# A change to a kernel

A Trainium2 kernel in raw Bass. Each change is traced through the code before it is run; then its result is given, and at the end why.

## The inputs

From the reference program:

~~~python
kernel_name = 'mk_decoder_postln_d1_seqx_r8_c48b53'
~~~

The reference program's inputs, by name, type and shape:

~~~text
x: float32 [64, 64, 256]
ctx_2048: float32 [64, 64, 256]
itok_BxS_0_1023: int32 [64, 64]
L0_attn_Wq: float32 [256, 2048]
L0_attn_Wk: float32 [256, 2048]
L0_attn_Wv: float32 [256, 2048]
L0_attn_Wproj: float32 [2048, 256]
L0_attn_q_rms_w: float32 [128]
L0_attn_k_rms_w: float32 [128]
L0_attn_subln_w: float32 [128]
L0_xattn_W_kvc: float32 [256, 64]
L0_xattn_W_dq: float32 [256, 96]
L0_xattn_W_uq: float32 [96, 2048]
L0_xattn_W_qr: float32 [96, 1024]
L0_xattn_W_uk: float32 [64, 2048]
L0_xattn_W_kr: float32 [64, 64]
L0_xattn_W_uv: float32 [64, 2048]
L0_xattn_W_o: float32 [2048, 256]
L0_ffn_w_gate: float32 [1024, 256]
L0_ffn_w_up: float32 [1024, 256]
L0_ffn_w_down: float32 [256, 1024]
~~~

## The kernel

This version passes the check below. Parts that the changes do not touch are left out, as marked.

~~~python
import concourse.bass as bass
from concourse import mybir
from concourse.alu_op_type import AluOpType as ALU
from contextlib import ExitStack
F32 = mybir.dt.float32
BF16 = mybir.dt.bfloat16
F16 = mybir.dt.float16
I32 = mybir.dt.int32
ACT = mybir.ActivationFunctionType
AX = mybir.AxisListType.X
P = 128
B, T, C = 64, 64, 256
TOK = B * T
H, D = 16, 128
CC = C // P
TILE = 512
NT = TOK // TILE
PB = TILE // P
HT = TILE // 2
NB = TOK // P
BT = TILE // T
KVC, QC, R = 64, 96, 64
HP = H // 2
# ... lines 24 to 26 left out
SCALE = (D + R) ** -0.5
# ... lines 28 to 34 left out
def wait(eng, sem, count):
    if not isinstance(count, int) or count > 0:
        eng.wait_ge(sem, count)
# ... lines 38 to 61 left out
        def sb(name, shape, dt, where=ctx):
            return where.enter_context(nc.sbuf_tensor(name, shape, dt))
# ... lines 64 to 75 left out
def self_attention(nc, a, X, norm, ident, eps_col, late, sem, sb, part):
# ... lines 77 to 84 left out
    q_sq, k_sq, y_sq = sb("q_sq", [P, TILE], F32), sb("k_sq", [P, TILE], F32), sb("y_sq", [P, TILE], F32)
    q_sql, k_sql, y_sql = sb("q_sql", [P, TILE], BF16), sb("k_sql", [P, TILE], BF16), sb("y_sql", [P, TILE], BF16)
    q, ql = sb("q", [P, 2, TILE], F32), sb("ql", [P, 2, TILE], BF16)
    kh, kl = sb("k_hi", [P, 2, TILE], BF16), sb("k_lo", [P, 2, TILE], BF16)
    rk = sb("rk", [P, 2, HT], F32)
    y, yl = sb("y", [P, TILE], F32), sb("yl", [P, TILE], BF16)
    v, vl = sb("v", [P, 4, TILE], F32), sb("vl", [P, 4, TILE], BF16)
# ... lines 92 to 96 left out
    def ps(name, n=TILE):
        return part.enter_context(nc.psum_tensor(name, [P, n], F32))
    qkssP, kP, svP, qyssP = ps("qkssP"), ps("kP"), ps("svP"), ps("qyssP")
    pyP, projP = ps("pyP", 2 * TILE), ps("projP", PB * C)
# ... lines 101 to 104 left out
    s_q, s_k, s_v, s_s, s_pt, s_y, s_proj = (sem("a_" + n) for n in ("q", "k", "v", "s", "pt", "y", "proj"))
# ... lines 106 to 123 left out
    with nc.Block() as block:
        @block.sync
        def _(sp):
            xsrc = a["xT"].rearrange("(c p) t -> p c t", p=P)
            def load_x(i):
                sp.dma_start(x_stage[:, i % 2], xsrc[:, :, i * TILE:(i + 1) * TILE]).then_inc(s_xld[i % 2], 16)
            def load_w(h):
                sp.dma_start(w_stage[:, :], a["wqkvp"][h * P:(h + 1) * P, :] if isinstance(h, int)
# ... lines 132 to 134 left out
            for k, n in enumerate(("q_rms_w", "k_rms_w", "subln_w")):
                sp.dma_start(qkw[:, k:k + 1], a["L0_attn_" + n].rearrange("(p o) -> p o", o=1)).then_inc(s_const, 16)
            sp.dma_start(ident[:, :], a["ident"]).then_inc(s_const, 16)
            load_x(1)
            sp.dma_start(bias[:, :, :], a["bias"].rearrange("p (h n) -> p h n", h=H)).then_inc(s_biasld, 16)
            sp.wait_ge(s_wlo, 2)
            load_w(1)
            sp.wait_ge(s_xlo, 1)
            load_x(2)
            sp.dma_start(X[:, :, :], a["x"].rearrange("(n p) c -> p n c", p=P)).then_inc(s_xtok, 16)
            for i in range(3, NT):
                sp.wait_ge(s_xlo, i - 1)
                load_x(i)
            for dst, src, signal in late["loads"]:
                sp.dma_start(dst, src).then_inc(signal, 16)
            csrc = a["ctxT"].rearrange("(c p) t -> p c t", p=P)
            for i in range(2):
                sp.wait_ge(s_xlo, NT - 1 + i)
                sp.dma_start(x_stage[:, i % 2], csrc[:, :, i * TILE:(i + 1) * TILE]).then_inc(late["s_ctx"][i % 2], 16)
            with sp.Fori(2, H) as h:
                sp.wait_ge(s_wlo, 2 * h)
                load_w(h)
        @block.tensor
        def _(pe):
# ... lines 159 to 171 left out
            def slot(g, j, n, has):
                t, parity = j % NT, j // NT % 2
                tok = slice(t * TILE, (t + 1) * TILE)
                if has(0):
# ... lines 176 to 185 left out
                    for b in range(PB):
                        for c in range(CC):
                            for i, (u, z) in enumerate(PASSES):
                                last = nc.tensor.matmul(svP[:, b * D:(b + 1) * D],
                                                        xT[:, u, c, t * TILE + b * P:t * TILE + (b + 1) * P], weight(parity, z, 2, c),
# ... lines 191 to 223 left out
                if has(1):
# ... lines 225 to 236 left out
                    last.then_inc(s_s, 1)
                if has(2):
# ... lines 239 to 242 left out
                    for m in range(PB // 2):
                        for p in range(2):
                            d = slice((2 * p + m) * D, (2 * p + m + 1) * D)
                            col = slice(m * P + p * T, m * P + (p + 1) * T)
                            for k, (u, z) in enumerate(PASSES):
                                for half in range(2):
                                    rows = slice(half * T, (half + 1) * T)
                                    v_part = high(v[:, s, :], rows, d.start, d.stop) if u == 0 else vl[rows, s, d]
                                    last = nc.tensor.matmul(pyP[:, half * TILE + col.start:half * TILE + col.stop], v_part, p_parts[z][rows, col],
# ... lines 252 to 257 left out
        def _(act):
            def high_x(i):
                act.wait_ge(s_xld[i % 2], 16 * (i // 2 + 1))
                nc.scalar.activation(xT[:, 0, :, i * TILE:(i + 1) * TILE], x_stage[:, i % 2], ACT.Copy).then_inc(s_xhi, 1)
# ... lines 262 to 266 left out
            def slot(g, j, n, has):
# ... lines 268 to 288 left out
                if has(0):
# ... lines 290 to 292 left out
                    wait(act, s_s, n - 1)
# ... lines 294 to 306 left out
                if has(0):
                    wait(act, s_s, n - 1)
# ... lines 309 to 326 left out
        def _(dve):
            def low_x(i):
                dve.wait_ge(s_xhi, i + 1)
                nc.vector.tensor_tensor(xT[:, 1, :, i * TILE:(i + 1) * TILE], x_stage[:, i % 2], xT[:, 0, :, i * TILE:(i + 1) * TILE],
# ... lines 331 to 339 left out
            def low_weights(k):
                qr, qrl, stage = late["qr"], late["qrl"], late["x_stage"]
                half = H * R // 2
# ... lines 343 to 354 left out
            def slot(g, j, n, has):
                if has(2):
# ... lines 357 to 359 left out
                    wait(dve, s_s, n - 1)
# ... lines 361 to 365 left out
                    for b in range(PB):
                        last = nc.vector.scalar_tensor_tensor(scores[:, b, :], svP[:, b * T:(b + 1) * T], r[:, b:b + 1], row, ALU.mult, ALU.add)
# ... lines 368 to 370 left out
                if has(4):
# ... lines 372 to 377 left out
                    for b in range(PB):
                        acc = X[:, jj * PB + b, :]
                        last = nc.vector.scalar_tensor_tensor(acc, projP[:, b * C:(b + 1) * C], r[:, PB + b:PB + b + 1], acc, ALU.mult, ALU.add)
# ... lines 381 to 393 left out
                if has(1) or has(3):
# ... lines 395 to 401 left out
                    nc.vector.scalar_tensor_tensor(mean_sq[:, cols], qyssP[:, cols], 1.0 / D, eps_qy[:, (j - 3) % 2, cols],
                                                   ALU.mult, ALU.add).then_inc(s_mean, 1)
# ... lines 404 to 410 left out
                if has(0):
                    s = j % 2
                    wait(dve, s_ke, n + 1)
                    wait(dve, s_s, n - 1)
# ... lines 415 to 438 left out
        def _(pool):
            def low_part(dst, src):
                return nc.gpsimd.tensor_tensor(dst[:, :], src[:, :], high(src, slice(None), 0, TILE), ALU.subtract)
# ... lines 442 to 454 left out
            def slot(g, j, n, has):
# ... lines 456 to 462 left out
                if has(0):
# ... lines 464 to 470 left out
                    wait(pool, s_s, n - 1)
# ... lines 472 to 483 left out
class Norm:
# ... lines 485 to 492 left out
    def moments(self, dve):
        nc, stats, mean, gap, var = self.nc, self.stats, self.mean, self.gap, self.var
        dve.wait_ge(self.s_stats, NB)
        nc.vector.tensor_tensor(mean[:, :], stats[:, :, 1], stats[:, :, 4], ALU.add).then_inc(self.s_small, 1)
        nc.vector.tensor_tensor(gap[:, :], stats[:, :, 1], stats[:, :, 4], ALU.subtract).then_inc(self.s_small, 1)
        nc.vector.tensor_tensor(var[:, :], stats[:, :, 2], stats[:, :, 5], ALU.add).then_inc(self.s_small, 1)
# ... lines 499 to 502 left out
        nc.vector.scalar_tensor_tensor(var[:, :], var[:, :], 1.0 / C, gap[:, :], ALU.mult, ALU.add).then_inc(self.s_small, 1)
# ... lines 504 to 517 left out
def cross_weights(a, sem, sb):
    x_stage = sb("x_stage", [P, 2, CC, TILE], F32)
# ... lines 520 to 524 left out
    qr, qrl = sb("qr", [P, H * R], F32), sb("qrl", [P, H * R], BF16)
    dql, kvl = sb("dql", [P, CC, QC], BF16), sb("kvl", [P, CC, KVC], BF16)
    low_ctx = sb("low_ctx", [P, CC, TILE], BF16)
    dqf, kvf, wkr = sb("dqf", [P, CC, QC], F32), sb("kvf", [P, CC, KVC], F32), sb("wkr", [KVC, 2 * R], F32)
# ... lines 529 to 534 left out
    loads = [(keys[:, :], a["keys"], s_seg), (seg[0:T, :], a["segT"], s_seg), (seg[T:P, :], a["segT"], s_seg),
             (dqf[:, :, :], by_rows("L0_xattn_W_dq"), s_w), (kvf[:, :, :], by_rows("L0_xattn_W_kvc"), s_w),
             (wkr[:, :], a["wkr"], s_w), (tabs[:, :, :], a["rope"].rearrange("p (k t) -> p k t", k=3), s_w),
             (uqT[:, :, :], by_rows("uqT"), s_w), (ukT, by_rows("ukT"), s_w), (uvT, by_rows("uvT"), s_w),
             (wo, by_rows("L0_xattn_W_o"), s_w), (qr[0:QC, :], a["qr"], s_w)]
    return {"x_stage": x_stage, "s_ctx": [sem("l_ctx0"), sem("l_ctx1")], "okv": okv, "wo": wo, "ukT": ukT, "uvT": uvT, "uqT": uqT, "qr": qr, "qrl": qrl, "dql": dql, "kvl": kvl, "low_ctx": low_ctx, "dqf": dqf, "kvf": kvf, "wkr": wkr,
            "tabs": tabs, "mask": mask, "s_mask": sem("l_mask"), "seg": seg, "segf": segf, "keys": keys, "loads": loads,
            "s_weights": s_w, "weights": 9 * 16, "s_seg": s_seg, "s_segf": sem("l_segf"), "s_square": sem("l_square"), "s_ffn": sem("l_ffn"), "s_abs": sem("l_abs"), "w_sums": sb("w_sums", [P, 3], F32)}
def start_cross(nc, a, norm, ident, late, sem, own, kept):
    X, eps_col = norm.X, norm.eps_col
    wo, uqT, ukT, uvT, dqf, dql, kvf, kvl, wkr, tabs, stage, low_ctx = (late[n] for n in (
        "wo", "uqT", "ukT", "uvT", "dqf", "dql", "kvf", "kvl", "wkr", "tabs", "x_stage", "low_ctx"))
    WQ, WB, qcf, qcl, kf, kl, KVf, KVl, xf, xl, turned, moved = (kept[n] for n in (
        "WQ", "WB", "qcf", "qcl", "kf", "kl", "KVf", "KVl", "xf", "xl", "turned_k", "moved_k"))
    def ps(name, n=TILE):
        return own.enter_context(nc.psum_tensor(name, [P, n], F32))
    kvP, krP, tkP, qcP = ps("kvP"), ps("krP"), ps("tkP"), ps("qcP")
    xtP = [ps("xtP0"), ps("xtP1")]
    foldP = [ps("fold0"), ps("fold1")]
    s_kv, s_kr, s_tk, s_qc, s_xt, s_fold = (sem("p_" + n) for n in ("kv", "kr", "tk", "qc", "xt", "fold"))
    s_kf, s_KV, s_xf, s_qcf, s_fhi = (sem("p_" + n) for n in ("kf", "KV", "xf", "qcf", "fhi"))
    s_turn, s_moved, s_kadd, s_norm, s_flo, s_zero, s_xl = (sem("p_" + n) for n in ("turn", "moved", "kadd", "norm", "flo", "zero", "xl"))
    GA, GB = TILE // (2 * KVC), TILE // C
    folds = [("A", i) for i in range(HP // GA)] + [("B", i) for i in range(HP // GB)]
    def fold_dst(k, z):
        kind, i = folds[k]
        return WQ[0:QC, z, i * GA:(i + 1) * GA, :] if kind == "A" else WB[:, z, i * GB:(i + 1) * GB]
    def fold_src(k):
        kind, i = folds[k]
        return (foldP[k % 2][0:QC, :].rearrange("p (g n) -> p g n", g=GA) if kind == "A"
                else foldP[k % 2][:, :].rearrange("p (g n) -> p g n", g=GB))
    with nc.Block() as block:
        @block.sync
        def _(sp):
            sp.wait_ge(s_turn, 1)
            sp.dma_start(moved[0:R, :], turned[R:P, :]).then_inc(s_moved, 16)
        @block.tensor
        def _(pe):
            def fold(k):
                kind, i = folds[k]
                wait(pe, s_flo, k - 1)
                for f in range(2 * (GA if kind == "A" else GB)):
                    if kind == "A":
                        h = 2 * GA * i + f
                        last = nc.tensor.matmul(foldP[k % 2][0:QC, f * KVC:(f + 1) * KVC], uqT[:, h, :], ukT[:, h, :], start=True, stop=True)
                    else:
                        h, rows = 2 * GB * i + f, KVC * (f % 2)
                        last = nc.tensor.matmul(foldP[k % 2][rows:rows + KVC, f // 2 * C:(f // 2 + 1) * C], uvT[:, h, :], wo[:, h, :], start=True, stop=True)
                last.then_inc(s_fold, 1)
            pe.wait_ge(late["s_weights"], late["weights"])
            kv_product(nc, kvP, late, 0).then_inc(s_kv, 1)
            fold(0)
            fold(1)
            pe.wait_ge(s_kf, 1)
            nc.tensor.matmul(krP[:, :], wkr[:, :], kf[0:KVC, 0, :], start=True, stop=True).then_inc(s_kr, 1)
            for b in range(PB):
                last = nc.tensor.transpose(tkP[:, b * KVC:(b + 1) * KVC], kf[0:KVC, 0, b * P:(b + 1) * P], ident[0:KVC, 0:KVC])
            last.then_inc(s_tk, 1)
            fold(2)
            pe.wait_ge(s_norm, 1)
            for c in range(CC):
                for b in range(PB):
                    last = nc.tensor.transpose(xtP[c][:, b * P:(b + 1) * P], X[:, b, c * P:(c + 1) * P], ident[:, :])
                last.then_inc(s_xt, 1)
# ... lines 599 to 604 left out
        def _(act):
# ... lines 606 to 613 left out
            kv_copy(nc, kf[:, 0, :], kvP).then_inc(s_kf, 1)
# ... lines 615 to 625 left out
            fold_high(3)
            act.wait_ge(s_qc, 1)
            nc.scalar.activation(qcf[0:QC, 0, :], qcP[0:QC, :], ACT.Copy).then_inc(s_qcf, 1)
            fold_high(4)
            fold_high(5)
            act.wait_ge(norm.s_shift, 1)
            for b in range(PB, 2 * PB):
                norm.by_scalar(b)
        @block.vector
        def _(dve):
            def fold_low(k):
                dve.wait_ge(s_fhi, k + 1)
                nc.vector.tensor_tensor(fold_dst(k, 1), fold_src(k), fold_dst(k, 0), ALU.subtract).then_inc(s_flo, 1)
            norm.moments(dve)
            dve.wait_ge(norm.s_rstd, 1)
            for b in range(PB):
                last = norm.by_vector(b)
            last.then_inc(s_norm, 1)
            norm.shifts(dve)
            nc.vector.memset(kept["ones"][:, :], 1.0)
            nc.vector.memset(kept["magic"][:, :], MAGIC)
            fold_low(0)
            fold_low(1)
            dve.wait_ge(s_kr, 1)
            nc.vector.tensor_tensor(turned[:, :].rearrange("p (b t) -> p b t", t=T), krP[:, :].rearrange("p (b t) -> p b t", t=T),
                                    tabs[:, 2, :].unsqueeze(1).to_broadcast([P, BT, T]), ALU.mult).then_inc(s_turn, 1)
            fold_low(2)
            dve.wait_ge(s_moved, 16)
            dve.wait_ge(s_turn, 1)
            nc.vector.tensor_tensor(kf[R:P, 0, :], turned[0:R, :], moved[0:R, :], ALU.add).then_inc(s_kadd, 1)
            for k in range(3, len(folds)):
                fold_low(k)
        @block.gpsimd
        def _(pool):
            nc.gpsimd.memset(WQ[QC:P].rearrange("p z g n -> p (z g n)").bitcast(F32), 0.0).then_inc(s_zero, 1)
            pool.wait_ge(s_zero, 1)
            nc.gpsimd.memset(KVf[0:T, :, :, KVC:P], 0.0).then_inc(s_zero, 1)
            pool.wait_ge(s_zero, 2)
            nc.gpsimd.memset(KVf[T:P, :, :, 0:KVC], 0.0).then_inc(s_zero, 1)
            pool.wait_ge(s_zero, 3)
            nc.gpsimd.memset(qcf[QC:P], 0.0).then_inc(s_zero, 1)
            pool.wait_ge(s_zero, 4)
            pool.wait_ge(s_KV, 1)
            low_of(nc.gpsimd, KVl[:, 0], KVf[:, 0].rearrange("p b n -> p (b n)"))
            for c in range(CC):
                pool.wait_ge(s_xf, c + 1)
                low_of(nc.gpsimd, xl[:, c, :], xf[:, c, :]).then_inc(s_xl, 1)
            pool.wait_ge(s_kadd, 1)
            low_of(nc.gpsimd, kl[:, 0, :], kf[:, 0, :])
            pool.wait_ge(s_qcf, 1)
            low_of(nc.gpsimd, qcl[:, 0, :], qcf[:, 0, :])
            pool.wait_ge(s_flo, len(folds))
def high_part(ap):
    return ap.bitcast(BF16)[:, 1::2]
def low_of(eng, dst, src):
    return eng.tensor_tensor(dst, src, high_part(src), ALU.subtract)
def kv_product(nc, dst, late, tile):
    last = None
    for c in range(CC):
        w, x = (high_part(late["kvf"][:, c, :]), late["kvl"][:, c, :]), (high_part(late["x_stage"][:, tile % 2, c, :]), late["low_ctx"][:, c, :])
        for i, (u, z) in enumerate(PASSES):
            for half in range(2):
                last = nc.tensor.matmul(dst[half * KVC:(half + 1) * KVC, 0:HT], w[u], x[z][:, half * HT:(half + 1) * HT],
                                        start=(c == 0 and i == 0), stop=(c == CC - 1 and i == 2))
    return last
def kv_copy(nc, dst, src):
    for half in range(2):
        last = nc.scalar.activation(dst[0:KVC, half * HT:(half + 1) * HT], src[half * KVC:(half + 1) * KVC, 0:HT], ACT.Copy)
    return last
def qc_product(nc, dst, late, xf, xl):
    last = None
    for c in range(CC):
        w, x = (high_part(late["dqf"][:, c, :]), late["dql"][:, c, :]), (high_part(xf[:, c, :]), xl[:, c, :])
        for i, (u, z) in enumerate(PASSES):
            last = nc.tensor.matmul(dst[0:QC, :], w[u], x[z], start=(c == 0 and i == 0), stop=(c == CC - 1 and i == 2))
    return last
def cross_attention(nc, a, X, norm, ident, late, ffn, sem, sb, part):
    kept = {"WQ": sb("WQ", [P, 2, HP, P], BF16), "WB": sb("WB", [P, 2, HP, C], BF16),
            "qcf": sb("qcf", [P, 2, TILE], F32), "qcl": sb("qcl", [P, 2, TILE], BF16),
            "kf": sb("kf", [P, 2, TILE], F32), "kl": sb("kl", [P, 2, TILE], BF16),
            "KVf": sb("KVf", [P, 2, PB, P], F32), "KVl": sb("KVl", [P, 2, TILE], BF16),
            "xf": sb("xf", [P, CC, TILE], F32), "xl": sb("xl", [P, CC, TILE], BF16),
            "turned_k": sb("turned_k", [P, TILE], F32), "moved_k": sb("moved_k", [R, TILE], F32),
            "identb": sb("identb", [P, P], BF16), "ones": sb("onesf", [P, P], F32), "magic": ffn["magic"], "identh": ffn["identh"]}
    WQ, WB, qcf, qcl, kf, kl, KVf, KVl, xf, xl, turned_k, moved_k, identb = (kept[n] for n in (
        "WQ", "WB", "qcf", "qcl", "kf", "kl", "KVf", "KVl", "xf", "xl", "turned_k", "moved_k", "identb"))
    with ExitStack() as own:
        start_cross(nc, a, norm, ident, late, sem, own, kept)
    tabs, mask, qr, qrl, stage, low_ctx, wkr = (late[n] for n in ("tabs", "mask", "qr", "qrl", "x_stage", "low_ctx", "wkr"))
    xqT, xsc, wsc = ffn["xqT"], ffn["xsc"], ffn["wsc"]
    qh = sb("qh", [P, 3, BT, 2, T], F32)
    qhl = sb("qhl", [P, 3, BT * 2 * T], BF16)
    turn, turned = sb("x_turn", [P, 2, TILE], F32), sb("x_turned", [P, 2, TILE], F32)
    probs = sb("x_probs", [P, 3, PB, 2, T], F32)
    pth, ptl = sb("x_pth", [P, 2, TILE], BF16), sb("x_ptl", [P, 2, TILE], BF16)
    ntop, total, inv = sb("x_ntop", [P, BT], F32), sb("x_total", [P, BT], F32), sb("x_inv", [P, BT], F32)
    oA, oB = sb("oA", [P, 2, 2, HT], F32), sb("oB", [P, 2, TILE], F32)
    spare = late["uqT"][:, :, :].rearrange("p h n -> p (h n)")
    xs = spare[:, 0:PB * C].rearrange("p (b c) -> p b c", b=PB)
    oBl = spare[:, PB * C:PB * C + TILE].bitcast(BF16).rearrange("p (s n) -> p s n", s=2)
    stats2, shift2 = sb("ln2_stats", [P, NB, 6], F32), sb("ln2_shift", [P, NB], F32)
    s_shift2 = sem("q_shift")
    moments, rstd2, xinv = sb("ln2_moments", [P, NB, 2], F32), sb("ln2_rstd", [P, NB], F32), sb("xinv", [P, NB], F32)
    winv = sb("winv", [P, 3], F32)
    def ps(name, n=TILE):
        return part.enter_context(nc.psum_tensor(name, [P, n], F32))
    latP, ropeP = ps("xlatP"), [ps("xropeP0"), ps("xropeP1")]
    sP, ptP, oP = ps("xsP"), ps("xptP"), ps("xoP")
    projP = ps("xprojP", PB * C)
    s_latP, s_ropeP, s_s, s_pt, s_o, s_proj, s_step = (sem("c_" + n) for n in ("latP", "ropeP", "s", "pt", "o", "proj", "step"))
    s_lat, s_turn, s_cos, s_qh, s_ql, s_top, s_exp, s_inv, s_norm = (sem("c_" + n) for n in (
        "lat", "turn", "cos", "qh", "ql", "top", "exp", "inv", "norm"))
    s_pth, s_ptl, s_oe, s_ol, s_acc = (sem("c_" + n) for n in ("pth", "ptl", "oe", "ol", "acc"))
    s_swap, s_ot = [sem("c_swap0"), sem("c_swap1")], [sem("c_ot0"), sem("c_ot1")]
    s_out, s_kturn, s_kadd, s_kmoved, s_ln1 = (sem("c_" + n) for n in ("out", "kturn", "kadd", "kmoved", "ln1"))
# ... lines 741 to 744 left out
    N = NT * HP
    S_AT, NORM_AT, T_AT, PTL_AT, PV_AT, PROJ_AT = 3, 4, 5, 6, 7, 9
    LAST = N + 2 * HP + 3
# ... lines 748 to 750 left out
    def step(n):
        j, g = divmod(n, HP)
        kind, c, tile = (("xt", 0, j + 1), ("xq", 0, j - 3), ("xq", 1, j - 3), ("kv", 0, j + 1),
                         ("xt", 1, j + 1), ("kr", 0, j + 1), ("qc", 0, j + 1), ("tk", 0, j + 1))[g]
        return (kind, c, tile) if 0 <= tile < NT and (kind != "xq" or n < LAST) else (None, 0, 0)
    STEPS = [step(n)[0] for n in range(LAST)]
    def steps_before(n):
        return sum(kind is not None for kind in STEPS[:n])
    def outs_before(n):
        return sum(kind not in (None, "kr") for kind in STEPS[:n])
    def turns_before(n):
        return STEPS[:n].count("kr")
    with nc.Block() as block:
        @block.sync
        def _(sp):
            csrc = a["ctxT"].rearrange("(c p) t -> p c t", p=P)
            def load_ctx(i):
                sp.dma_start(stage[:, i % 2], csrc[:, :, i * TILE:(i + 1) * TILE]).then_inc(s_ctx[i % 2], 16)
            def ffn_weights(k, name):
                cols = CC * DFF
                src = a[name].rearrange("(c p) n -> p c n", p=P)
                dst = late["okv"][:, k * cols:(k + 1) * cols].rearrange("p (c n) -> p c n", n=src.shape[2])
                sp.dma_start(dst, src).then_inc(late["s_ffn"], 16)
            load_ctx(2)
            for n in range(LAST):
                j, g = divmod(n, HP)
                if has(n, 0):
                    wait(sp, s_turn, n + 1)
                    wait(sp, s_qh, n - 1)
                    for h in range(2):
                        sp.dma_start(turned[1 - h::2, n % 2, :], turn[h::2, n % 2, :]).then_inc(s_swap[n % 2], 16)
                if has(n, PV_AT):
                    m = n - PV_AT
                    wait(sp, s_oe, m + 1)
                    wait(sp, s_proj, m - 1)
                    for par in range(2):
                        for i in range(2):
                            sp.dma_start(oB[i * KVC:(i + 1) * KVC, m % 2, par * HT:(par + 1) * HT],
                                         oA[par * KVC:(par + 1) * KVC, m % 2, i, :]).then_inc(s_ot[m % 2], 16)
                if step(n)[0] == "kr":
                    wait(sp, s_kturn, turns_before(n + 1))
                    wait(sp, s_kadd, turns_before(n))
                    sp.dma_start(moved_k[0:R, :], turned_k[R:P, :]).then_inc(s_kmoved, 16)
                if g == 4 and j + 3 < NT:
                    wait(sp, s_step, steps_before(n))
                    load_ctx(j + 3)
                if 1 <= n < 4:
                    ffn_weights(n - 1, ("wgT", "wuT", "wdT")[n - 1])
        @block.tensor
        def _(pe):
            def other(n):
                kind, c, tile = step(n)
                if kind is None:
                    return
                wait(pe, s_oe, min(max(n - PV_AT + 1, 0), N))
                wait(pe, s_out, outs_before(n))
                wait(pe, s_kturn, turns_before(n))
                if kind == "xq":
                    wait(pe, s_xs, tile + 1)
                    for b in range(PB):
                        last = nc.tensor.transpose(oP[:, b * P:(b + 1) * P], xs[:, b, c * P:(c + 1) * P], ident[:, :])
                elif kind == "xt":
                    wait(pe, s_ln1, tile - 1)
                    for b in range(PB):
                        last = nc.tensor.transpose(oP[:, b * P:(b + 1) * P], X[:, tile * PB + b, c * P:(c + 1) * P], ident[:, :])
                elif kind == "kv":
                    wait(pe, s_low_ctx, CC * tile)
                    last = kv_product(nc, oP, late, tile)
                elif kind == "kr":
                    last = nc.tensor.matmul(oP[:, :], wkr[:, :], kf[0:KVC, tile % 2, :], start=True, stop=True)
                elif kind == "qc":
                    wait(pe, s_xl, CC * tile)
                    last = qc_product(nc, oP, late, xf, xl)
                else:
                    for b in range(PB):
                        last = nc.tensor.transpose(oP[:, b * KVC:(b + 1) * KVC], kf[0:KVC, tile % 2, b * P:(b + 1) * P], ident[0:KVC, 0:KVC])
                last.then_inc(s_step, 1)
            for n in range(LAST):
                if has(n, S_AT):
                    m = n - S_AT
                    tile, s = m // HP, m % 3
# ... lines 832 to 837 left out
                    for b in range(BT):
                        key = slice(b % PB * P + b // PB * T, b % PB * P + b // PB * T + T)
                        k_parts = high_part(kf[:, tile % 2, key]), kl[:, tile % 2, key]
# ... lines 841 to 843 left out
                    last.then_inc(s_s, 1)
                if has(n, 0):
                    tile, g = divmod(n, HP)
                    wait(pe, s_qcl, tile)
                    qc = high_part(qcf[:, tile % 2, :]), qcl[:, tile % 2, :]
                    rope_w = high_part(qr[:, g * P:(g + 1) * P]), qrl[:, g * P:(g + 1) * P]
                    wait(pe, s_qh, n - 1)
                    for i, (u, z) in enumerate(PASSES):
                        last = nc.tensor.matmul(ropeP[n % 2][:, :], rope_w[u], qc[z], start=(i == 0), stop=(i == 2))
                    last.then_inc(s_ropeP, 1)
                    wait(pe, s_lat, n)
                    for i, (u, z) in enumerate(PASSES):
                        last = nc.tensor.matmul(latP[:, :], WQ[:, u, g, :], qc[z], start=(i == 0), stop=(i == 2))
                    last.then_inc(s_latP, 1)
                if has(n, T_AT):
                    m = n - T_AT
                    wait(pe, s_norm, m + 1)
# ... lines 861 to 864 left out
                if has(n, PV_AT):
                    m = n - PV_AT
                    tile = m // HP
# ... lines 868 to 870 left out
                    wait(pe, s_kturn, turns_before(n))
# ... lines 872 to 878 left out
                if has(n, PROJ_AT):
                    m = n - PROJ_AT
                    g = m % HP
                    wait(pe, s_ol, m + 1)
                    if g == 0:
                        wait(pe, s_acc, m // HP)
                    for b in range(PB):
                        o_parts = high_part(oB[:, m % 2, b * P:(b + 1) * P]), oBl[:, m % 2, b * P:(b + 1) * P]
                        for i, (u, z) in enumerate(PASSES):
                            last = nc.tensor.matmul(projP[:, b * C:(b + 1) * C], o_parts[u], WB[:, z, g], start=(g == 0 and b % 2 == 0 and i == 0),
                                                    stop=(g == HP - 1 and b % 2 == 1 and i == 2))
# ... lines 890 to 896 left out
        def _(act):
            def copy_out(n):
                kind, c, tile = step(n)
                if kind in (None, "kr"):
                    return
                wait(act, s_step, steps_before(n + 1))
                if kind == "xq":
                    last = nc.scalar.activation(xqT[:, c, tile * TILE:(tile + 1) * TILE], oP[:, :], ACT.Copy, bias=-MAGIC)
                elif kind == "xt":
                    last = nc.scalar.activation(xf[:, c, :], oP[:, :], ACT.Copy)
                elif kind == "kv":
                    wait(act, s_s, HP * (tile - 1))
                    last = kv_copy(nc, kf[:, tile % 2, :], oP)
                elif kind == "qc":
                    last = nc.scalar.activation(qcf[0:QC, tile % 2, :], oP[0:QC, :], ACT.Copy)
                else:
                    wait(act, s_o, HP * (tile - 1))
# ... lines 914 to 918 left out
            for n in range(LAST):
                j, g = divmod(n, HP)
# ... lines 921 to 948 left out
                if has(n, 0):
                    wait(act, s_latP, n + 1)
                    wait(act, s_s, n - 2)
                    for i in range(2):
                        last = nc.scalar.activation(qh[0:KVC, n % 3, :, i, :], latP[i * KVC:(i + 1) * KVC, :].rearrange("p (b t) -> p b t", b=BT),
                                                    ACT.Copy, scale=SCALE)
# ... lines 955 to 980 left out
        def _(dve):
            def by_token(ap):
                return ap.rearrange("p (b t) -> p b t", b=BT)
            for n in range(LAST):
                j, g = divmod(n, HP)
                if has(n, NORM_AT):
                    m = n - NORM_AT
                    wait(dve, s_exp, m + 1)
                    wait(dve, s_norm, m)
# ... lines 990 to 995 left out
                if has(n, S_AT):
                    m = n - S_AT
                    wait(dve, s_s, m + 1)
                    wait(dve, s_exp, m)
                    nc.vector.tensor_reduce(ntop[:, :], by_token(sP[:, :]), AX, ALU.max, negate=True).then_inc(s_top, 1)
                u = j - 2
                if g == 1 and 0 <= u < NT:
                    acc = X[:, u * PB:(u + 1) * PB, :]
                    wait(dve, s_proj, HP * (u + 1))
                    nc.vector.tensor_tensor(acc, projP[:, :].rearrange("p (b c) -> p b c", b=PB), acc, ALU.add).then_inc(s_acc, 1)
                if has(n, 0):
                    wait(dve, s_ropeP, n + 1)
                    wait(dve, s_swap[n % 2], 32 * (n // 2))
                    nc.vector.tensor_tensor(by_token(turn[:, n % 2]), by_token(ropeP[n % 2][:, :]), tabs[:, 1, :].unsqueeze(1).to_broadcast([P, BT, T]),
                                            ALU.mult).then_inc(s_turn, 1)
                if has(n, 1):
                    m = n - 1
                    wait(dve, s_swap[m % 2], 32 * (m // 2 + 1))
                    wait(dve, s_cos, m + 1)
                    wait(dve, s_s, m - 2)
                    for i in range(2):
                        rows = slice(i * R, (i + 1) * R)
                        last = nc.vector.tensor_tensor(qh[KVC:P, m % 3, :, i, :], by_token(ropeP[m % 2][rows, :]), by_token(turned[rows, m % 2]), ALU.add)
                    last.then_inc(s_qh, 1)
                if has(n, 0):
                    wait(dve, s_turn, n + 1)
                    rope = by_token(ropeP[n % 2][:, :])
                    nc.vector.tensor_tensor(rope, rope, tabs[:, 0, :].unsqueeze(1).to_broadcast([P, BT, T]), ALU.mult).then_inc(s_cos, 1)
                kind, _, tile = step(n)
                if kind == "kr":
                    wait(dve, s_step, steps_before(n + 1))
# ... lines 1027 to 1037 stand in the diff
                        wait(dve, s_acc, u + 1)
                        for i in range(u * PB + 2 * g - 4, u * PB + 2 * g - 2):
                            nc.vector.bn_stats(stats2[:, i, :], X[:, i, :]).then_inc(s_stats, 1)
                        for i in range(u * PB + 2 * g - 4, u * PB + 2 * g - 2):
                            wait(dve, s_stats, i + 1)
                            nc.vector.bn_aggr(moments[:, i, :], stats2[:, i, :]).then_inc(s_mom, 1)
                    if g == 4:
                        wait(dve, s_root, u + 1)
                        nc.vector.scalar_tensor_tensor(shift2[:, own], moments[:, own, 0], -1.0, rstd2[:, own], ALU.mult, ALU.mult).then_inc(s_shift2, 1)
                    if g == 7:
                        wait(dve, s_ln2, u + 1)
                        nc.vector.tensor_reduce(xsc[:, own], X[:, own, :], AX, ALU.max, apply_absolute_value=True).then_inc(s_max, 1)
                        wait(dve, s_max, u + 1)
                        nc.vector.tensor_scalar(xsc[:, own], xsc[:, own], EPS, 1.0 / 127.0, ALU.max, ALU.mult).then_inc(s_sc, 1)
                        wait(dve, s_sc, u + 1)
                        nc.vector.reciprocal(xinv[:, own], xsc[:, own]).then_inc(s_xinv, 1)
                k = n - WEIGHTS_AT
                cols = CC * DFF
                if k == 4:
                    wait(dve, s_sum, 1)
                    nc.vector.tensor_scalar(wsc[:, :], latP[:, 0:3], 1.0 / (C * DFF), EPS, ALU.mult, ALU.add).then_inc(s_wsc, 1)
                    wait(dve, s_wsc, 1)
                    nc.vector.reciprocal(winv[:, :], wsc[:, :]).then_inc(s_winv, 1)
                if 5 <= k < 8:
                    w = late["okv"][:, (k - 5) * cols:(k - 4) * cols]
                    wait(dve, s_wm, k - 4)
# ... lines 1064 to 1066 left out
            nc.vector.tensor_scalar(ffn["gsc"][:, :], xsc[:, :], wsc[:, 0:1], None, ALU.mult)
            nc.vector.tensor_scalar(ffn["usc"][:, :], xsc[:, :], wsc[:, 1:2], None, ALU.mult)
        @block.gpsimd
        def _(pool):
            for n in range(LAST):
                j, g = divmod(n, HP)
                if has(n, NORM_AT):
                    m = n - NORM_AT
                    wait(pool, s_inv, m + 1)
                    p_ = probs[:, m % 3].rearrange("p b q s -> p (b q) s")
                    nc.gpsimd.tensor_tensor(p_, p_, inv[:, :].unsqueeze(2).to_broadcast([P, BT, T]), ALU.mult).then_inc(s_norm, 1)
                if has(n, PROJ_AT):
                    m = n - PROJ_AT
                    wait(pool, s_ot[m % 2], 64 * (m // 2 + 1))
                    wait(pool, s_proj, m - 1)
                    low_of(nc.gpsimd, oBl[:, m % 2, :], oB[:, m % 2, :]).then_inc(s_ol, 1)
                t, u = j + 1, j - 3
                if g == 0 and 0 <= u < NT:
                    wait(pool, s_xinv, u + 1)
                    wait(pool, s_step, steps_before(HP * (u + 2) + 3) if u >= 1 else 0)
                    for b in range(PB):
                        i = u * PB + b
                        last = nc.gpsimd.tensor_scalar(xs[:, b, :], X[:, i, :], xinv[:, i:i + 1], MAGIC, ALU.mult, ALU.add)
                    last.then_inc(s_xs, 1)
                if g == 1 and 1 <= j < NT:
# ... lines 1092 to 1097 stand in the diff
                    low_of(nc.gpsimd, KVl[:, j % 2], KVf[:, j % 2].rearrange("p b n -> p (b n)")).then_inc(s_KVl, 1)
                if g in (1, 2) and t < NT:
                    wait(pool, s_ctx[t % 2], 16 * (t // 2 + 1))
                    wait(pool, s_step, steps_before(HP * (t - 2) + 4) if t >= 2 else 0)
                    low_of(nc.gpsimd, low_ctx[:, g - 1, :], stage[:, t % 2, g - 1, :]).then_inc(s_low_ctx, 1)
                if g in (3, 5) and t < NT:
                    c = g // 5
                    wait(pool, s_out, outs_before(n))
                    wait(pool, s_step, steps_before(HP * (t - 2) + 7) if t >= 2 else 0)
                    low_of(nc.gpsimd, xl[:, c, :], xf[:, c, :]).then_inc(s_xl, 1)
                if g == 7 and t < NT:
                    wait(pool, s_out, outs_before(n))
                    low_of(nc.gpsimd, qcl[:, t % 2, :], qcf[:, t % 2, :]).then_inc(s_qcl, 1)
                if has(n, 1):
                    m = n - 1
                    wait(pool, s_lat, m + 1)
                    wait(pool, s_qh, m + 1)
                    wait(pool, s_s, m - 2)
                    low_of(nc.gpsimd, qhl[:, m % 3, :], qh[:, m % 3].rearrange("p b i t -> p (b i t)")).then_inc(s_ql, 1)
def ffn_buffers(sb):
    wg, wu, wd = sb("wg", [P, CC, DFF], BF16), sb("wu", [P, CC, DFF], BF16), sb("wd", [P, FC, C], BF16)
    return {"wg": wg, "wu": wu, "wd": wd, "flat": [w[:, :, :].rearrange("p a b -> p (a b)") for w in (wg, wu, wd)],
            "xqT": sb("xqT", [P, CC, TOK], BF16), "wsc": sb("wsc", [P, 3], F32), "xsc": sb("xsc", [P, NB], F32),
            "gsc": sb("gsc", [P, NB], F32), "usc": sb("usc", [P, NB], F32), "magic": sb("magic", [P, 1], F32),
            "identh": sb("identh", [P, P], F16)}
def feed_forward(nc, X, ffn, out, sem, sb, part):
# ... lines 1124 to 1132 left out
    dP = [part.enter_context(nc.psum_tensor(n, [P, TILE], F32)) for n in ("dP0", "dP1")]
# ... lines 1134 to 1147 left out
    with nc.Block() as block:
        @block.tensor
        def _(pe):
            def slot(n, has):
                if has(0):
                    for w, dst, free, ready in ((wg, gP, s_sig, s_g), (wu, uP, s_h, s_u)):
                        wait(pe, free, n)
                        for f in range(DFF // TILE):
                            for c in range(CC):
                                last = nc.tensor.matmul(dst[:, f * TILE:(f + 1) * TILE], xqT[:, c, n * P:(n + 1) * P], w[:, c, f * TILE:(f + 1) * TILE],
# ... lines 1158 to 1200 left out
        def _(pool):
            def roots(m):
                own = groups[m]
                wait(pool, s_mom, own.stop)
                nc.gpsimd.tensor_scalar(rstd[:, own], moments[:, own, 1], EPS, None, ALU.add).then_inc(s_small, 1)
# ... lines 1206 to 1212 left out
            def slot(n, has):
                if has(3) and n - 3 < LATE:
# ... lines 1215 to 1217 left out
                    nc.gpsimd.tensor_tensor(x, ds[:, e % 2, :], x, ALU.add).then_inc(s_y, 1)
                if has(0):
# ... lines 1220 to 1223 left out
                    nc.gpsimd.tensor_scalar(hm[:, n % 2, :], hs[:, n % 2, :], hinv[:, n:n + 1], MAGIC16, ALU.mult, ALU.add).then_inc(s_hm, 1)
# ... lines 1225 to 1234 left out
        def _(sp):
            dst = out.rearrange("(n p) c -> p n c", p=P)
            for own in groups:
                if own.stop <= MAIN:
                    sp.wait_ge(s_by_act, own.stop)
                else:
                    sp.wait_ge(s_normed, own.stop - MAIN)
                sp.dma_start(dst[:, own, :], X[:, own, :]).then_inc(s_out, 16)
            sp.wait_ge(s_out, 16 * NG)
        @block.vector
        def _(dve):
            def slot(n, has):
# ... lines 1247 to 1256 left out
                if has(3):
                    e = n - 3
                    if e >= LATE:
                        x = X[:, e, :]
                        wait(dve, s_dn, e + 1)
                        wait(dve, s_dsc, e + 1)
                        wait(dve, s_y, e)
                        nc.vector.scalar_tensor_tensor(x, dP[e % 2][:, 0:C], dsc[:, e:e + 1], x, ALU.mult, ALU.add).then_inc(s_y, 1)
                    wait(dve, s_y, e + 1)
                    nc.vector.bn_stats(stats[:, e, :], X[:, e, :]).then_inc(s_stats, 1)
                    wait(dve, s_stats, e + 1)
                    nc.vector.bn_aggr(moments[:, e, :], stats[:, e, :]).then_inc(s_mom, 1)
            blocks(slot, 3)
            for m in (NG - 2, NG - 1):
                own = groups[m]
                dve.wait_ge(s_rstd, m + 1)
                for i in range(own.start, own.stop):
                    x = X[:, i, :]
                    nc.vector.tensor_scalar(x, x, moments[:, i, 0:1], rstd[:, i:i + 1], ALU.subtract, ALU.mult).then_inc(s_normed, 1)
def constants():
    import numpy as np
    dist = (np.arange(P)[:, None] % T) - np.arange(T)[None, :]
    slopes = np.array([2.0 ** (-8.0 * (h + 1) / H) for h in range(H)])
    bias = np.where(dist[:, None, :] >= 0, -dist[:, None, :] * slopes[None, :, None], NEG).reshape(P, H * T)
    half = R // 2
    freq = 1.0 / 10000.0 ** (np.arange(half) / half)
    ang = (np.arange(T)[:, None] * freq).T
    cos, sin = np.concatenate([np.cos(ang)] * 2), np.concatenate([-np.sin(ang), np.sin(ang)])
    cos, sin = (t.reshape(2, half, T).transpose(1, 0, 2).reshape(R, T) for t in (cos, sin))
    rope = np.concatenate([np.tile(cos * SCALE, (2, 1)), np.tile(-sin * SCALE, (2, 1)), np.concatenate([cos, sin])], axis=1)
    keys = np.tile(np.arange(T) + LOOKBACK / 2, (P, 1))
    return {"ident": np.eye(P, dtype=np.float32), "bias": bias.astype(np.float32),
            "rope": rope.astype(np.float32), "keys": keys.astype(np.float32)}
def kernel(**inputs):
    import numpy as np
    import concourse.bacc as bacc
    from concourse.bass_utils import run_bass_kernel_spmd
    nc = bacc.Bacc("TRN2", target_bir_lowering=False, num_devices=1)
    x = np.asarray(inputs["x"])
    halves = x.reshape(NT, PB, 2, T, C).transpose(0, 2, 1, 3, 4).reshape(TOK, C)
    arrays = {"x": x.reshape(TOK, C), "xT": halves.T,
              "ctxT": np.asarray(inputs["ctx_2048"]).reshape(NT, 2, PB, T, C).transpose(0, 2, 1, 3, 4).reshape(TOK, C).T,
              "segT": np.asarray(inputs["itok_BxS_0_1023"]).T}
    heads = [np.asarray(inputs["L0_attn_" + n]).reshape(CC, P, H, D).transpose(2, 1, 0, 3).reshape(H, P, CC * D) for n in ("Wq", "Wk", "Wv")]
    arrays["wqkvp"] = np.concatenate(heads + [np.asarray(inputs["L0_attn_Wproj"]).reshape(H, D, C)], axis=2).reshape(H * P, WCOLS)
    for name in ("L0_attn_q_rms_w", "L0_attn_k_rms_w",
                 "L0_attn_subln_w", "L0_xattn_W_dq", "L0_xattn_W_kvc", "L0_xattn_W_o"):
        arrays[name] = np.asarray(inputs[name])
    swap = np.concatenate([np.arange(R // 2, R), np.arange(R // 2)])
    W_kr, pairs = np.asarray(inputs["L0_xattn_W_kr"]), np.arange(R).reshape(2, R // 2).T.reshape(R)
    arrays["qr"] = np.asarray(inputs["L0_xattn_W_qr"]).reshape(QC, H, R)[:, :, pairs].reshape(QC, H * R)
    arrays["wkr"] = np.concatenate([W_kr[:, pairs], W_kr[:, swap[pairs]]], axis=1)
    for short, name in (("uqT", "L0_xattn_W_uq"), ("ukT", "L0_xattn_W_uk"), ("uvT", "L0_xattn_W_uv"),
                        ("wgT", "L0_ffn_w_gate"), ("wuT", "L0_ffn_w_up"), ("wdT", "L0_ffn_w_down")):
        arrays[short] = np.asarray(inputs[name]).T
    arrays.update(constants())
    arrays = {n: np.ascontiguousarray(v) for n, v in arrays.items()}
    a = {n: nc.dram_tensor("in_" + n, v.shape, mybir.dt.from_np(v.dtype), kind="ExternalInput").ap() for n, v in arrays.items()}
    out = nc.dram_tensor("out", (TOK, C), F32, kind="ExternalOutput").ap()
    build(nc, a, out)
    r = run_bass_kernel_spmd(nc, [{"in_" + n: v for n, v in arrays.items()}], core_ids=[0])
    return r.results[0]["out"].reshape(B, T, C)
~~~

## The check

Each version is built for the chip and then run in the instruction-level simulator with its race detector on. The run must end, and the outputs must be finite and agree with the reference within bounds. A version can fail by a data race, a semaphore race, a deadlock, NaN or inf, wrong values, a read of memory that it has not written, or a refusal by the build. The simulator fills memory that was never written with NaN and refuses most reads of bytes that still belong to an earlier tile. The race detector takes semaphore waits and drains, with what follows from them, as order. Queue order serves between TensorE's matmuls and transposes, except in the row-tile case below; on another engine it does not order a compute instruction's write after an earlier compute instruction's read, whatever the distance. It also counts as data races, when nothing orders them, two engines on one PSUM bank and 32-partition quadrant, reads included; two matmuls from different row tiles of one tiling mode into one bank and quadrant; and two Pool instructions in which different Q7 cores both read or both write the same 16 partitions, the cores being counted from each operand's start partition. A wait on an engine's compute instruction covers its earlier compute instructions. Most reads of SBUF or PSUM bytes last written under another tensor's name are refused, padding included.

## Change 1, to the kernel above

~~~diff
--- before.py
+++ after.py
@@ -1027,11 +1027,6 @@
                     wait(dve, s_kmoved, 16 * (tile - 1))
                     nc.vector.tensor_tensor(by_token(turned_k[:, :]), by_token(oP[:, :]), tabs[:, 2, :].unsqueeze(1).to_broadcast([P, BT, T]),
                                             ALU.mult).then_inc(s_kturn, 1)
-                if kind == "qc":
-                    wait(dve, s_kmoved, 16 * tile)
-                    wait(dve, s_kturn, tile)
-                    wait(dve, s_s, HP * (tile - 1))
-                    nc.vector.tensor_tensor(kf[R:P, tile % 2, :], turned_k[0:R, :], moved_k[0:R, :], ALU.add).then_inc(s_kadd, 1)
                 if 0 <= u < NT:
                     own = slice(u * PB, (u + 1) * PB)
                     if g in (2, 3):
@@ -1092,6 +1087,12 @@
                     wait(pool, s_kadd, j)
                     wait(pool, s_s, HP * (j - 1))
                     low_of(nc.gpsimd, kl[:, j % 2, :], kf[:, j % 2, :]).then_inc(s_kl, 1)
+                if step(n)[0] == "qc":
+                    tile = step(n)[2]
+                    wait(pool, s_kmoved, 16 * tile)
+                    wait(pool, s_kturn, tile)
+                    wait(pool, s_s, HP * (tile - 1))
+                    nc.gpsimd.tensor_tensor(kf[R:P, tile % 2, :], turned_k[0:R, :], moved_k[0:R, :], ALU.add).then_inc(s_kadd, 1)
                 if g == 4 and 1 <= j < NT:
                     wait(pool, s_out, outs_before(HP * j))
                     wait(pool, s_o, HP * (j - 1))
~~~

### Trace

1. The diff, hunk by hunk.
- Hunk 1 removes the "qc" block from the DVE stream: the add into `kf[R:P, tile % 2, :]` from `turned_k[0:R, :]` and `moved_k[0:R, :]`, its `s_kadd` increment, and its waits on `s_kmoved`, `s_kturn` and `s_s`.
- Hunk 2 puts the same add, waits and increment into the Pool stream, after the `g == 1` block. Shapes are unchanged.

2. When it runs. `step(n)` gives "qc" at g = 6 with tile = j + 1 < 8. So n = 6 (tile 1), 14, 30 (tile 4), up to 54 (tile 7). That is seven increments of `s_kadd`, as before, now all from Pool.

3. Operand legality. `kf`, `turned_k` and `moved_k` come from `sb`, in F32, so no PSUM operand reaches Pool. R = 64: both inputs lie on partitions 0 to 63, the output on 64 to 127. Does that offset matter? The check counts cores from each operand's start partition, so cores 0 to 3 read partitions 0 to 63 and write 64 to 127. That mapping is tested against the neighbours in steps 6 and 7.

4. Inputs written before the read. DVE writes `turned_k` at the "kr" step (g = 5) with `.then_inc(s_kturn, 1)`; `wait(pool, s_kturn, tile)` needs 1 at n = 6, 7 at n = 54. SP's copy into `moved_k[0:R, :]` adds 16 to `s_kmoved`, and `16 * tile` gives 16, 64, 112. Each wait names the current tile's writer.

5. Next overwrite of the inputs. For `moved_k`, SP has `wait(sp, s_kadd, turns_before(n))`: at n = 13, `turns_before(13)` = 1, the tile 1 add. That closes it. For `turned_k`, DVE's write at n = 13 has `wait(dve, s_step, steps_before(n + 1))` and `s_kmoved` at 16; neither names `s_kadd`. Is there a chain? Pool at n = 6 adds; at n = 7 the `has(n, 1)` block increments `s_ql` for m = 6, which covers the earlier add. PE's scores for m = 6 stand at n = 9, ahead of `other(13)` on the PE queue, which increments `s_step`. The scores' waits, lines 832 to 837, are left out. A printed chain exists too: Pool's `s_ol` for m = 0 comes at n = 9, after the add; `wait(pe, s_ol, m + 1)` at n = 9 holds PE, and the "kr" matmul of n = 13 follows it. For tile 6 (n = 46), `s_ol` at n = 47 precedes "kr" at n = 53. The overwrite is ordered.

6. The output against earlier Pool accesses. For tile 2 at n = 14 the add writes `kf[64:128, 0]` with cores 0 to 3. The earlier Pool reader of slot 0 is tile 0's `low_of` in `start_cross`, a previous block. For tile 3 at n = 22, slot 1 was read by `low_of(kl[:, 1], kf[:, 1])` at n = 9, which increments `s_kl`. The add waits for `s_s` ≥ 16, the last scores of tile 1, which consume `kl`; the PE wait on `s_kl` lies in the omitted lines 832 to 837. A printed chain: `s_ol` at n = 10 (m = 1) covers the n = 9 read, PE waits on it at n = 10, and scores m = 15 at n = 18 follow. `wait(pool, s_s, HP * (tile - 1))` therefore orders it, and covers PE's reads of `kf` as well.

7. Different cores on the same partitions. The Trainium skill, page GPSIMD Engine Reference, warns that consecutive Pool instructions are no barrier between cores. The later reader `low_of(kl[:, j % 2], kf[:, j % 2])` at n = 9 reads partitions 64 to 127 with cores 4 to 7, behind `wait(pool, s_kadd, j)`, so the data dependency holds. The check also counts two Pool instructions whose different cores both write the same 16 partitions. The add writes partitions 64 to 127 with cores 0 to 3. At n = 6 the next Pool instruction is the `has(n, 1)` block, m = 5: `low_of(nc.gpsimd, qhl[:, m % 3, :], ...)`, writing all 128 partitions, 64 to 127 with cores 4 to 7. Its waits are `s_lat` ≥ 6, `s_qh` ≥ 6, `s_s` ≥ 3. These come from ScalarE, DVE and PE work for m = 5 and m = 2. With the add gone from DVE, none of them follows `s_kadd`. The two writes to partitions 64 to 127 by different cores are unordered, already at tile 1.

8. Deadlock. The add waits on DVE's n = 5 step, SP's copy at n = 5 and scores up to n = 8·tile − 6, all earlier slots. `s_kadd` waiters at n = 9 and n = 13 come later. No cycle forms.

9. Semaphores. `s_kadd` keeps one producer with rising counts. SP's next `s_kmoved` copy waits for `s_kadd`, so only one copy is in flight at a time.

10. Weighing. Values, counts and byte-level dependencies close. The open place is step 7: the offset output puts cores 0 to 3 on partitions 64 to 127 beside an unordered full-width Pool write. The buffers differ (`kf`, `qhl`), but the check words its rule by partitions. The forecast is a data race at n = 6; a build refusal of the offset operand is the lesser risk.

Verdict before the run: it fails with a data race (chance of passing: 22 in 100).

### Result

The version failed with a data race.

~~~text
RaceCondition: Serialization hazard (Pool instruction with Q7 core 4 writing SBUF partitions 64-79 then Pool instruction with Q7 core 0 writing SBUF partitions 64-79): the earlier instruction is Pool instruction #842 and engine Pool is only synchronized with Pool instructions through #839 when the current instruction issues; two Q7 cores both reading, or both writing, the same 16 SBUF partitions at the same time can corrupt data and hang the Pool engine (seen on trn2 hardware). Make the Pool engine wait for the earlier instruction's completion before it issues the current one.
Earlier instruction:
I-38693 :  PL TensorTensor wait:S[c_inv]>=3 out=[dt.float32@x_probs_set+1024:[[1536, 128], [1, 512]]] in=[dt.float32@x_probs_set+1024:[[1536, 128], [1, 512]], dt.float32@x_inv_set:[[8, 128], [1, 8], [0, 64]]] op=AluOpType.mult  update:S[c_norm]++1
Current instruction:
I-38696 :  PL TensorTensor wait:S[c_kturn]>=1 out=[dt.float32@kf_set+66048:[[1024, 64], [1, 512]]] in=[dt.float32@turned_k_set:[[512, 64], [1, 512]], dt.float32@moved_k_set:[[512, 64], [1, 512]]] op=AluOpType.add  update:S[c_kadd]++1
~~~

## Trying a fix

Step 7 named the hazard on partitions 64 to 127, but paired the add with the later `qhl` write. The message pairs it with an earlier instruction, #842: `c_inv` >= 3 is `m + 1` with m = 2, so the `probs` multiply of n = 6 (`NORM_AT` = 4). Its core 4 writes partitions 64-79. The add, waiting for `c_kturn` >= 1, writes them with core 0, while Pool is synchronized only through #839. Moving the `kf[R:P, ...]` add to Pool set this off. A repair needs completion waits on both sides: on `s_norm` before the add at n = 6, on `s_ol` from n = 14, where the `oBl` write stands between, and on `s_kadd` before the full-width `qhl` write. Waits beside the add serve all seven tiles.

~~~diff
--- before.py
+++ after.py
@@ -1090,8 +1090,11 @@
                 if step(n)[0] == "qc":
                     tile = step(n)[2]
+                    wait(pool, s_norm, n - NORM_AT + 1)
+                    wait(pool, s_ol, n - PROJ_AT + 1)
                     wait(pool, s_kmoved, 16 * tile)
                     wait(pool, s_kturn, tile)
                     wait(pool, s_s, HP * (tile - 1))
                     nc.gpsimd.tensor_tensor(kf[R:P, tile % 2, :], turned_k[0:R, :], moved_k[0:R, :], ALU.add).then_inc(s_kadd, 1)
+                    wait(pool, s_kadd, tile)
                 if g == 4 and 1 <= j < NT:
                     wait(pool, s_out, outs_before(HP * j))
~~~

At n = 6 the count on `s_norm` is 3 and the one on `s_ol` is negative, so `wait` skips it. At n = 14 they are 10 and 6, both reached by Pool instructions already issued. `s_kadd` equals `tile` after each add. Every neighbour is then ordered and no cycle forms. What remains is a DVE ordering in left-out lines that leaned on the removed `s_kturn` or `s_s` wait; the printed chains make that unlikely. Chance of passing: 88 in 100.

The patched version passed the check.

The pass confirms that the completion waits around the add end the reported race; it does not show each wait needed, and the patched version was not run on a chip. This cures the fault and keeps the add on Pool, giving up overlap between Q7 cores there. From n = 14 `s_ol` already covers the multiply. The forecast's "At n = 14 they are 10 and 6" is false: `n - NORM_AT + 1` gives 11.

## Why change 1 failed

The rule comes from the check and the message: two unordered Pool instructions must not have different Q7 cores both writing, or both reading, the same 16 partitions, even in different buffers. Cores are counted from each operand's start partition. In the passing kernel the add ran on VectorE, outside this rule. The message reports corruption and hangs seen on trn2.

The trace in hindsight. Step 7 decided it, with the right rule and the right slot, n = 6, but a different pair: it looked at the Pool write after the add and not at the one before it. Step 6 tested earlier Pool accesses to `kf` alone and never reached the multiply.

The `qhl` pair of step 7 is open in the failing version too; the patched version closes it with `wait(pool, s_kadd, tile)`. Steps 5 and 6 met left-out score waits and closed on printed `s_ol` chains, taking `has` and the place of `other(n)` from unprinted lines. The doubt of step 10 is settled: the build accepted the offset operands.

To carry over. When an instruction is moved onto Pool and its operands, or those of its neighbours there, start at different partitions, list the Pool instructions both before and after it, whatever buffers they touch. Compare reads with reads and writes with writes. Where another core reads the same 16 partitions in both, or writes them in both, check that the later instruction waits, directly or through a chain, for the completion of the earlier one.
